# A change to a kernel

A Trainium2 kernel in Tile. Each change is traced through the code before it is run; then its result is given, and at the end why.

## The inputs

The reference program's inputs, by name, type and shape:

~~~text
L0_attn_a_x: float32 [8, 512, 256]
L0_attn_a_W_q: float32 [256, 256]
L0_attn_a_W_k: float32 [256, 256]
L0_attn_a_W_v: float32 [256, 256]
L0_attn_b_q_w: float32 [16, 64, 256]
L0_attn_b_q_b: float32 [16, 1, 64]
L0_attn_b_k_w: float32 [16, 64, 256]
L0_attn_b_k_b: float32 [16, 1, 64]
L0_attn_b_v_w: float32 [16, 64, 256]
L0_attn_b_v_b: float32 [16, 1, 64]
L0_attn_b_l_w: float32 [256, 1024]
L0_attn_b_l_b: float32 [1, 256]
L0_ffn_W_r: float32 [256, 256]
L0_ffn_W_k: float32 [256, 256]
L0_ffn_W_v: float32 [256, 256]
L0_ffn_mu_r: float32 [256]
L0_ffn_mu_k: float32 [256]
~~~

## The kernel

This version passes the check below.

~~~python
from contextlib import ExitStack
import concourse.bass as bass
import concourse.tile as tile
from concourse import mybir
from concourse._compat import with_exitstack
from concourse.masks import make_identity
F32 = mybir.dt.float32
AF = mybir.ActivationFunctionType
ALU = mybir.AluOpType
AX = mybir.AxisListType
P = 128
B, S, D = 8, 512, 256
H, HD = 16, 64
NT = S // P
KC = D // P
NP = H // 2
HS = S // 2
LN_EPS = 1e-5
NORM_EPS = 1e-12
BANK = 1.72
FFN = 1.1 + 6 * BANK
FAST = BANK / 2
BANKS = 4
X_LANDS = 12.0
PASS = {"T": 0.3, "A": 0.1, "V": 0.1, "G": 0.1}
class Steps:
    def __init__(self, gen, due, lead):
        self.gen, self.due, self.rank = gen, due, due - lead
        self.advance(None)
    def advance(self, end):
        try:
            step = self.gen.send(end)
        except StopIteration:
            self.live = False
            return
        self.live = True
        self.on, self.cost, self.ready = step[:3]
        self.gate = step[3] if len(step) > 3 else -1
        self.mark = step[4] if len(step) > 4 else None
class Order:
    def __init__(self):
        self.free = {"T": 0.0, "A": 0.0, "V": 0.0, "G": 0.0}
        self.chains, self.period, self.spent = [], -1, 0.0
        self.marks = {None: 0.0}
        self.banks, self.current = [], None
    @property
    def now(self):
        return self.free["T"]
    def add(self, gen, due, lead=0):
        self.chains.append(Steps(gen, due, lead))
    def place(self, on, us, ready):
        self.free[on] = max(self.free[on], ready) + us
        return self.free[on] + PASS[on]
    def take(self):
        while not self.vacant():
            self.run(self.banks[-BANKS])
        self.banks.append(self.current)
    def give(self):
        self.banks = [None if c is self.current else c for c in self.banks]
    def vacant(self):
        return len(self.banks) < BANKS or self.banks[-BANKS] is None
    def start(self, c):
        return max(c.ready, self.free[c.on], self.marks[c.mark])
    def run(self, c):
        if c.on == "T":
            self.spent += c.cost
        end = self.place(c.on, c.cost, max(c.ready, self.marks[c.mark]))
        outer, self.current = self.current, c
        c.advance(end)
        self.current = outer
        if not c.live:
            self.chains.remove(c)
    def able(self, most=99.0):
        return [
            c for c in self.chains
            if c.mark in self.marks and c.gate <= self.period
            and (c.on != "T" or c.cost <= most and self.vacant())
        ]
    def first(self, a):
        c = min(a, key=self.start)
        same = [d for d in a if d.on == c.on and self.start(d) <= self.start(c) + 0.4]
        return min(same, key=lambda d: (d not in self.banks, d.rank))
    def fill(self, budget=0.0, slack=1.0):
        begin = self.spent
        late = {"V": slack, "A": slack, "G": slack + 2.0}
        while True:
            a = [
                c for c in self.able(2 * (budget - (self.spent - begin)))
                if (self.start(c) <= self.now + 0.2 if c.on == "T"
                    else self.start(c) + c.cost <= self.now + late[c.on])
            ]
            if not a:
                return
            self.run(self.first(a))
    def until(self, period):
        while any(c.due <= period for c in self.chains):
            self.run(self.first(self.able()))
    def finish(self):
        self.period = 10**6
        while self.chains:
            self.run(self.first(self.able()))
@with_exitstack
def kernel_body(ctx: ExitStack, tc: tile.TileContext, a: dict, out: bass.AP):
    nc = tc.nc
    const = ctx.enter_context(tc.tile_pool(name="const", bufs=1))
    res = ctx.enter_context(tc.tile_pool(name="res", bufs=4))
    one = ctx.enter_context(tc.tile_pool(name="one", bufs=1))
    two = ctx.enter_context(tc.tile_pool(name="two", bufs=2))
    small = ctx.enter_context(tc.tile_pool(name="small", bufs=8))
    epool = ctx.enter_context(tc.tile_pool(name="epool", bufs=6))
    cpool = ctx.enter_context(tc.tile_pool(name="cpool", bufs=6))
    heads = ctx.enter_context(tc.tile_pool(name="heads", bufs=3))
    parts = ctx.enter_context(tc.tile_pool(name="parts", bufs=2))
    ps_sc = ctx.enter_context(tc.tile_pool(name="ps_sc", bufs=2, space=bass.MemoryType.PSUM))
    ps_mm = ctx.enter_context(tc.tile_pool(name="ps_mm", bufs=BANKS, space=bass.MemoryType.PSUM))
    ctx.enter_context(tc.manual_schedule())
    order = Order()
    x, asked = {}, {}
    def load_x(b, queues=None):
        x[b] = res.tile([P, NT, D], F32, tag="x", name=f"x_{b}")
        asked[b] = order.now
        rows = a["x"][b].rearrange("(t p) d -> p t d", p=P)
        if queues is None:
            nc.sync.dma_start(out=x[b], in_=rows)
        else:
            for t in range(NT):
                queues[t % len(queues)].dma_start(out=x[b][:, t, :], in_=rows[:, t, :])
            asked[b] -= X_LANDS
    def weight(name, shape, queue):
        t = const.tile(shape, F32, tag=name, name=name)
        queue.dma_start(out=t, in_=a[name])
        return t
    load_x(0, [nc.sync, nc.scalar])
    wkv = const.tile([P, KC, 2 * D], F32, tag="wkv", name="wkv")
    for kc in range(KC):
        (nc.sync, nc.scalar)[kc].dma_start(out=wkv[:, kc, :], in_=a["wkv"][:, kc, :])
    load_x(1)
    wq = weight("wq", [P, KC, D], nc.scalar)
    mu = weight("mu", [P, 2, KC], nc.gpsimd)
    fk = weight("fk", [P, KC, D], nc.sync)
    fr = weight("fr", [P, KC, D], nc.scalar)
    fv = weight("fv", [P, KC, D], nc.sync)
    ident = const.tile([P, P], F32, tag="ident", name="ident")
    make_identity(nc, ident)
    neg_half = const.tile([P, 4], F32, tag="neg_half", name="neg_half")
    nc.gpsimd.memset(neg_half, -0.5)
    mean_s = const.tile([P, P], F32, tag="mean_s", name="mean_s")
    nc.gpsimd.memset(mean_s, 1.0 / S)
    bias = const.tile([P, 2, NP], F32, tag="bias", name="bias")
    nc.gpsimd.dma_start(out=bias[:, 0, :], in_=a["qb"])
    nc.gpsimd.dma_start(out=bias[:, 1, :], in_=a["kb"])
    aq = weight("aq", [P, KC, H * HD], nc.sync)
    ak = weight("ak", [P, KC, H * HD], nc.scalar)
    av = weight("av", [P, KC, H * HD], nc.sync)
    vb = const.tile([P, H * HD], F32, tag="vb", name="vb")
    lb = const.tile([P, 1, D], F32, tag="lb", name="lb")
    dbias = const.tile([P, 2, NP // 2], F32, tag="dbias", name="dbias")
    dvb = const.tile([P, 2, 2 * P], F32, tag="dvb", name="dvb")
    nc.gpsimd.dma_start(out=vb, in_=a["vb"].partition_broadcast(P))
    nc.gpsimd.dma_start(out=lb[:, 0, :], in_=a["lb"].partition_broadcast(P))
    def bank(name):
        order.take()
        return ps_mm.tile([P, 512], F32, tag="mm", name=name)
    sets = {}
    def buffers(own):
        if own not in sets:
            s = {
                n: one.tile([P, 2, 512], F32, tag=f"{n}{own}", name=f"{n}{own}")
                for n in ("xn", "xr", "xk")
            }
            s["ka"], s["r"] = s["xn"], s["xk"]
            s["xp"] = one.tile([P, 2, KC, HS + 1], F32, tag=f"xp{own}", name=f"xp{own}")
            nc.gpsimd.memset(s["xp"][:, 0, :, 0:1], 0.0)
            sets[own] = s
        return sets[own]
    def chunks(t, h):
        return t[:, h, :].rearrange("p (k s) -> p k s", k=KC)
    def tiles(t, h):
        return t[:, h, :].rearrange("p (t d) -> p t d", t=2)
    def normed_t(src, name, s, h, dst, ready, gate=-1):
        ready = yield "V", 1.15, ready
        mv = small.tile([P, 2, 2], F32, tag="mv", name=f"mv_{name}_{h}")
        for u in range(2):
            st = small.tile([P, 6], F32, tag="st", name=f"st_{name}_{h}_{u}")
            nc.vector.bn_stats(st, src[:, 2 * h + u, :])
            nc.vector.bn_aggr(mv[:, u, :], st)
        ready = yield "G", 0.95, ready
        rstd = small.tile([P, 2], F32, tag="rstd", name=f"rstd_{name}_{h}")
        nc.gpsimd.tensor_scalar(rstd, mv[:, :, 1], LN_EPS, 1.0, ALU.add, ALU.mult)
        nc.gpsimd.tensor_tensor(rstd, rstd, neg_half[:, :2], ALU.pow)
        ready = yield "V", 0.72, ready
        xn = tiles(s["xn"], h)
        for u in range(2):
            nc.vector.tensor_scalar(
                xn[:, u, :], src[:, 2 * h + u, :], mv[:, u, 0:1], rstd[:, u : u + 1],
                ALU.subtract, ALU.mult,
            )
        ready = yield "T", 0.55, ready, gate
        ps = bank(f"tr_{name}_{h}").rearrange("p (k s) -> p k s", k=KC)
        for kc in range(KC):
            for u in range(2):
                nc.tensor.transpose(
                    ps[:, kc, u * P : (u + 1) * P], xn[:, u, kc * P : (kc + 1) * P], ident
                )
        ready = yield "A", 0.65, ready
        to = dst()
        if h == 0 and to is None:
            nc.scalar.copy(s["xp"][:, 1, :, 0:1], ps[:, :, HS - 1 : HS])
        if to is None:
            to = s["xp"][:, h, :, 1:]
        nc.scalar.copy(to, ps)
        order.give()
        order.marks[name, h] = ready
        return ready
    def rows(name, lhs, rhs):
        ps = bank(name)
        n = len(lhs)
        for u in range(2):
            for i in range(n):
                nc.tensor.matmul(
                    ps[:, u * D : (u + 1) * D],
                    lhsT=lhs[i][:, u * P : (u + 1) * P],
                    rhs=rhs[i],
                    start=(i == 0),
                    stop=(i == n - 1),
                )
        return ps
    def chunks_of(w):
        return [w[:, kc, :] for kc in range(KC)]
    def half_of(xb, h):
        return xb[:, 2 * h : 2 * h + 2, :].rearrange("p t d -> p (t d)")
    def ffn(xb, name, s, h, ready, add_on):
        ready = yield from normed_t(xb, name, s, h, lambda: None, ready)
        ready = yield "G", 1.05, ready, -1, (name, 0)
        xp = s["xp"][:, h]
        xr, xk = chunks(s["xr"], h), chunks(s["xk"], h)
        nc.gpsimd.tensor_tensor(xr, xp[:, :, 1:], xp[:, :, :HS], ALU.subtract)
        for i, dst in ((1, xk), (0, xr)):
            ready = yield "V", 0.84, ready
            for kc in range(KC):
                nc.vector.scalar_tensor_tensor(
                    dst[:, kc, :], xr[:, kc, :], mu[:, i, kc : kc + 1], xp[:, kc, :HS],
                    ALU.mult, ALU.add,
                )
            if i == 1:
                mixed = ready
        done = yield "T", BANK, mixed
        ps = bank(f"k_{name}_{h}")
        for dc in range(KC):
            for kc in range(KC):
                nc.tensor.matmul(
                    ps[:, dc * HS : (dc + 1) * HS], lhsT=fk[:, kc, dc * P : (dc + 1) * P],
                    rhs=xk[:, kc, :], start=(kc == 0), stop=(kc == KC - 1),
                )
        done = yield "A", 0.6, done
        ka, r = s["ka"][:, h, :], s["r"][:, h, :]
        nc.scalar.activation(ka, ps, AF.Relu)
        squared = yield "V", 0.7, done
        nc.vector.scalar_tensor_tensor(ka, ps, 0.5, ka, ALU.mult, ALU.mult)
        order.give()
        ready = yield "T", BANK, ready
        ps = rows(f"r_{name}_{h}", chunks_of(xr), chunks_of(fr))
        yield "A", 0.6, ready
        nc.scalar.activation(r, ps, AF.Tanh, scale=0.5)
        order.give()
        ready = yield "T", BANK, squared
        ps = rows(f"o_{name}_{h}", chunks_of(chunks(s["ka"], h)), chunks_of(fv))
        ready = yield "V", 0.7, ready
        nc.vector.scalar_tensor_tensor(r, r, 1.0, ps, ALU.add, ALU.mult)
        order.give()
        return (yield from add_to(xb, h, r, ready, add_on))
    def add_to(xb, h, r, ready, add_on):
        ready = yield *(("V", 0.7) if add_on is nc.vector else ("G", 1.3)), ready
        xt = half_of(xb, h)
        add_on.tensor_tensor(xt, xt, r, ALU.add)
        return ready
    xta, vh, fronts = {}, {}, set()
    halves, means = {}, {}
    def both(key):
        halves[key] = halves.get(key, 0) + 1
        return halves[key] == 2
    def add_front(b):
        if b < B and (b < 2 or b - 1 in fronts) and b in x:
            for h in range(2):
                order.add(linear(b, h), *due_of(b))
    def due_of(b):
        return (-1 if b == 0 else NP * b - 4), NP
    def adder(b):
        return nc.vector if b < 2 else nc.gpsimd
    def power(dst, src, b, h, i, ready):
        ready = yield "G", 0.95, ready
        nc.gpsimd.tensor_scalar(dst, src, NORM_EPS**2, 1.0, ALU.max, ALU.mult)
        nc.gpsimd.tensor_tensor(dst, dst, neg_half[:, :2], ALU.pow)
        return ready
    def linear(b, h):
        xb, s = x[b], buffers(b == 1)
        ready = yield from normed_t(
            xb, f"a{b}", s, h, lambda: s["xp"][:, h, :, 1:], asked[b] + X_LANDS
        )
        xt, kv = s["xp"][:, h, :, 1:], tiles(s["ka"], h)
        ss = small.tile([P, 2], F32, tag="ss", name=f"ssk_{b}_{h}")
        arrived = ready
        for u in range(2):
            ready = yield "T", BANK, arrived
            ps = bank(f"kv_{b}_{h}_{u}")
            for kc in range(KC):
                nc.tensor.matmul(
                    ps, lhsT=xt[:, kc, u * P : (u + 1) * P], rhs=wkv[:, kc, :],
                    start=(kc == 0), stop=(kc == KC - 1),
                )
            ready = yield "A", 0.96, ready
            vs = two.tile([P, D], F32, tag="av", name=f"av_{b}_{h}_{u}")
            nc.scalar.copy(vs, ps[:, D:])
            sq = one.tile([P, D], F32, tag="sq", name=f"sqk_{b}_{h}_{u}")
            nc.scalar.activation(sq, ps[:, :D], AF.Square, accum_out=ss[:, u : u + 1])
            if u == 1:
                order.add(queries(b, h), *due_of(b))
            ready = yield "V", 0.42, ready
            nc.vector.tensor_mul(kv[:, u, :], ps[:, :D], vs)
            order.give()
        rn = small.tile([P, 2], F32, tag="rn", name=f"rnk_{b}_{h}")
        ready = yield from power(rn, ss, b, h, 0, ready)
        for u in range(2):
            ready = yield "V", 0.45, ready
            if b not in means:
                means[b] = kv[:, u, :]
                nc.vector.tensor_scalar(means[b], kv[:, u, :], rn[:, u : u + 1], None, ALU.mult)
            else:
                nc.vector.scalar_tensor_tensor(
                    means[b], kv[:, u, :], rn[:, u : u + 1], means[b], ALU.mult, ALU.add
                )
        if both(f"a{b}"):
            order.add(mean(b, ready), *due_of(b))
    def queries(b, h):
        s = buffers(b == 1)
        xt = s["xp"][:, h, :, 1:]
        ready = yield "T", BANK, order.marks[f"a{b}", h]
        ps = rows(f"q_{b}_{h}", chunks_of(xt), chunks_of(wq))
        ready = yield "A", 1.8, ready
        ss = small.tile([P, 2], F32, tag="ss", name=f"ssq_{b}_{h}")
        for u in range(2):
            sq = one.tile([P, D], F32, tag="sq", name=f"sqq_{b}_{h}_{u}")
            nc.scalar.activation(
                sq, ps[:, u * D : (u + 1) * D], AF.Square, accum_out=ss[:, u : u + 1]
            )
        nc.scalar.copy(s["r"][:, h, :], ps)
        order.give()
        rn = small.tile([P, 2], F32, tag="rnq", name=f"rnq_{b}_{h}")
        ready = yield from power(rn, ss, b, h, 1, ready)
        halves[b, h] = rn
        order.marks["q", b, h] = ready
    def mean(b, ready):
        ready = yield "T", 0.43, ready
        ps = bank(f"gf_{b}")
        nc.tensor.matmul(ps[:, :D], lhsT=mean_s, rhs=means[b], start=True, stop=True)
        ready = yield "A", 0.4, ready
        gf = one.tile([P, D], F32, tag="gf", name=f"gf_{b}")
        nc.scalar.copy(gf, ps[:, :D])
        order.give()
        for h in range(2):
            order.add(front(b, h, gf, ready), *due_of(b))
    def front(b, h, gf, ready):
        xb, s = x[b], buffers(b == 1)
        ready = yield "V", 0.84, ready, -1, ("q", b, h)
        rn, qs = halves[b, h], tiles(s["r"], h)
        for u in range(2):
            nc.vector.scalar_tensor_tensor(
                qs[:, u, :], qs[:, u, :], rn[:, u : u + 1], gf, ALU.mult, ALU.mult
            )
        ready = yield from add_to(xb, h, s["r"][:, h, :], ready, adder(b))
        ready = yield from ffn(xb, f"f{b}", s, h, ready, adder(b))
        def to():
            if b not in xta:
                xta[b] = two.tile([P, KC, S], F32, tag="xta", name=f"xta_{b}")
            return xta[b][:, :, h * HS : (h + 1) * HS]
        ready = yield from normed_t(xb, f"n{b}", s, h, to, ready, NP * (b - 1) - 3)
        if not both(f"f{b}"):
            if b == 0:
                order.add(values(0, 0), 0)
        else:
            if b:
                order.add(sums_of_rows(b, ready), NP * b - 3)
            fronts.add(b)
            if b:
                add_front(b + 1)
        yield "G", 1.3, ready
        xh = xb[:, 2 * h : 2 * h + 2, :]
        nc.gpsimd.tensor_tensor(xh, xh, lb.to_broadcast([P, 2, D]), ALU.add)
    xts, blocks = {}, {}
    def sums_of_weights(w, tag, split):
        s = const.tile([P, 3, H * HD // 2], F32, tag=tag, name=tag)
        blocks[tag] = s
        v = [split(w[:, kc, :]) for kc in range(KC)]
        (a11, a21), (a12, a22) = v
        s1, s2, s4 = (s[:, i, :].rearrange("p (g c) -> p g c", g=a11.shape[1]) for i in range(3))
        for dst, x0, x1, op in (
            (s1, a21, a22, ALU.add), (s2, s1, a11, ALU.subtract), (s4, a12, s2, ALU.subtract),
            (a21, a11, a21, ALU.subtract),
        ):
            ready = yield "G", 1.3, 0.0
            nc.gpsimd.tensor_tensor(dst, x0, x1, op)
        order.marks[tag] = ready
    def sums_of_rows(b, ready):
        (b11, b12), (b21, b22) = (
            (xta[b][:, kc, :HS], xta[b][:, kc, HS:]) for kc in range(KC)
        )
        for i in range(4):
            ready = yield "G", 0.7, ready, NP * (b - 1) + 5
            if i == 0:
                t = xts[b] = one.tile([P, 3, HS], F32, tag="xts", name=f"xts_{b}")
            dst, x0, x1 = (
                (t[:, 1, :], b22, b12), (b12, b12, b11), (t[:, 0, :], b22, b12),
                (t[:, 2, :], b21, t[:, 0, :]),
            )[i]
            nc.gpsimd.tensor_tensor(dst, x0, x1, ALU.subtract)
        order.marks["xts", b] = ready
    def blocks_of_rows(b):
        t = xts[b]
        return [
            xta[b][:, 0, :HS], xta[b][:, 1, :HS], xta[b][:, 1, HS:], t[:, 2, :],
            xta[b][:, 0, HS:], t[:, 0, :], t[:, 1, :],
        ]
    def blocks_of_weights(w, sums, split, g):
        n = split(w[:, 0, :])[0].shape[2]
        (a11, s3), (a12, a22) = (
            [v[:, g, :] for v in split(w[:, kc, :])] for kc in range(KC)
        )
        s1, s2, s4 = (sums[:, i, g * n : (g + 1) * n] for i in range(3))
        return [a11, a12, s4, a22, s1, s2, s3]
    def seven(name, mul, c, begin, join):
        (c11, c12), (c21, c22) = c
        def product(n):
            ready = yield "T", FAST, 0.0
            ps = bank(f"m{n}_{name}")
            mul(ps, n - 1)
            return ps.rearrange("p (u s) -> p u s", u=2), ready
        ps, ready = yield from product(1)
        u1 = yield from begin(ps, c11, ready)
        ps, ready = yield from product(6)
        u2 = yield "V", 0.7, max(ready, u1)
        nc.vector.tensor_tensor(c12, ps, c11, ALU.add)
        order.give()
        ps, ready = yield from product(2)
        p2 = yield "A", 0.6, ready
        a2 = parts.tile([P, 2, HS], F32, tag="part", name=f"part_{name}")
        nc.scalar.copy(a2, ps)
        order.give()
        ps, ready = yield from product(7)
        u3 = yield from join(ps, c21, c12, max(ready, u2))
        ps, ready = yield from product(5)
        ready = yield "A", 0.6, ready
        nc.scalar.copy(c22, ps)
        order.give()
        u4 = yield "G", 1.3, max(ready, u3)
        nc.gpsimd.tensor_tensor(c12, c12, c22, ALU.add)
        u7 = yield "G", 1.3, u4
        nc.gpsimd.tensor_tensor(c22, c22, c21, ALU.add)
        ps, ready = yield from product(3)
        yield "V", 0.7, max(ready, u4)
        nc.vector.tensor_tensor(c12, ps, c12, ALU.add)
        order.give()
        ps, ready = yield from product(4)
        yield "V", 0.7, max(ready, u7)
        nc.vector.tensor_tensor(c21, ps, c21, ALU.add)
        order.give()
        yield "G", 1.3, p2
        nc.gpsimd.tensor_tensor(c11, c11, a2, ALU.add)
    def split_pairs(w):
        v = w.rearrange("p (g i c) -> p g i c", i=2, c=P)
        return v[:, :, 0, :], v[:, :, 1, :]
    def split_values(w):
        v = w.rearrange("p (g i c) -> p g i c", i=2, c=2 * P)
        return v[:, :, 0, :], v[:, :, 1, :]
    def project_pairs(g):
        b, p = divmod(g, NP)
        lhs = [
            blocks_of_weights(w, blocks[tag], split_pairs, p // 2)
            for w, tag in ((aq, "sums_q"), (ak, "sums_k"))
        ]
        rhs = blocks_of_rows(b)
        for i in range(2):
            qk[g + i] = heads.tile([P, 2, S], F32, tag="qk", name=f"qk_{g + i}")
        def mul(ps, n):
            for w in range(2):
                nc.tensor.matmul(
                    ps[:, w * HS : (w + 1) * HS], lhsT=lhs[w][n], rhs=rhs[n],
                    start=True, stop=True,
                )
        def begin(ps, dst, ready):
            ready = yield "A", 0.82, ready
            for w in range(2):
                nc.scalar.activation(
                    dst[:, w, :], ps[:, w, :], AF.Identity, bias=bias[:, w, p : p + 1]
                )
            order.give()
            return ready
        def join(ps, dst, part, ready):
            ready = yield "V", 0.84, ready
            for w in range(2):
                nc.vector.scalar_tensor_tensor(
                    dst[:, w, :], ps[:, w, :], dbias[:, w, p // 2 : p // 2 + 1], part[:, w, :],
                    ALU.add, ALU.add,
                )
            order.give()
            return ready
        c = [[qk[g + i][:, :, j * HS : (j + 1) * HS] for j in range(2)] for i in range(2)]
        yield from seven(f"qk_{g}", mul, c, begin, join)
    def values_fast(b, half):
        rhs = blocks_of_weights(av, blocks["sums_v"], split_values, half)
        lhs = blocks_of_rows(b)
        v = vh[b, half] = one.tile([P, NT, 512], F32, tag=f"v{half}", name=f"v_{b}_{half}")
        def mul(ps, n):
            for u in range(2):
                nc.tensor.matmul(
                    ps[:, u * HS : (u + 1) * HS], lhsT=lhs[n][:, u * P : (u + 1) * P],
                    rhs=rhs[n], start=True, stop=True,
                )
        def spread(row):
            return row.unsqueeze(1).to_broadcast([P, 2, 256])
        def begin(ps, dst, ready):
            ready = yield "V", 0.7, ready
            nc.vector.tensor_tensor(
                dst, ps, spread(vb[:, half * 512 : half * 512 + 256]), ALU.add
            )
            order.give()
            return ready
        def join(ps, dst, part, ready):
            ready = yield "V", 0.7, ready
            nc.vector.tensor_tensor(dst, ps, spread(dvb[:, half, :]), ALU.add)
            order.give()
            ready = yield "G", 1.3, ready
            nc.gpsimd.tensor_tensor(dst, dst, part, ALU.add)
            return ready
        c = [
            [v[:, 2 * j : 2 * j + 2, i * 256 : (i + 1) * 256] for j in range(2)] for i in range(2)
        ]
        yield from seven(f"v_{b}_{half}", mul, c, begin, join)
    def values(b, half):
        cols = slice(half * 512, half * 512 + 512)
        for t in range(NT):
            done = yield "T", BANK, 0.0, -1, (f"n{b}", t // 2)
            if t == 0:
                vh[b, half] = one.tile([P, NT, 512], F32, tag=f"v{half}", name=f"v_{b}_{half}")
            ps = bank(f"v_{b}_{half}_{t}")
            for kc in range(KC):
                nc.tensor.matmul(
                    ps, lhsT=xta[b][:, kc, t * P : (t + 1) * P], rhs=av[:, kc, cols],
                    start=(kc == 0), stop=(kc == KC - 1),
                )
            if t == NT - 1:
                order.add(sums_of_rows(b, done), 0)
            yield "V", 0.7, done
            nc.vector.tensor_tensor(vh[b, half][:, t, :], ps, vb[:, cols], ALU.add)
            order.give()
        for w, tag, split in (
            (aq, "sums_q", split_pairs), (ak, "sums_k", split_pairs), (av, "sums_v", split_values)
        ):
            order.add(sums_of_weights(w, tag, split), 2 if w is av else 1)
    ctxt = {}
    def project_out(b, half):
        pairs = range(half * NP // 2, (half + 1) * NP // 2)
        lead = 2 * NP * (b == B - 1)
        for tp in range(NT // 2):
            ready = yield "T", 2 * BANK, 0.0, NP * b + 4 + 4 * half
            ps = rows(
                f"y_{b}_{half}_{tp}",
                [ctxt[b, p][:, tp * HS : (tp + 1) * HS] for p in pairs],
                [al[:, p, :] for p in pairs],
            )
            ready = yield "V", 0.7, ready
            xt = half_of(x[b], tp)
            nc.vector.tensor_tensor(xt, ps, xt, ALU.add)
            order.give()
            if half == 1:
                order.add(tail(b, tp, ready), NP * (b + 2) + 1, lead)
        if half == 0:
            order.add(project_out(b, 1), NP * b + 10, lead)
    def tail(b, h, ready):
        last = b == B - 1
        add_on = nc.vector if last else nc.gpsimd
        yield from ffn(x[b], f"g{b}", buffers(not last), h, ready, add_on)
        ts = slice(2 * h, 2 * h + 2)
        rows_out = out[b].rearrange("(t p) d -> p t d", p=P)
        nc.sync.dma_start(out=rows_out[:, ts, :], in_=x[b][:, ts, :])
        if both(f"g{b}") and b + 4 < B:
            load_x(b + 4)
            add_front(b + 4)
    qk, es, sums, vsc = {}, {}, {}, {}
    def project(g, which):
        b, p = divmod(g, NP)
        w = (aq, ak)[which]
        if g not in qk:
            qk[g] = heads.tile([P, 2, S], F32, tag="qk", name=f"qk_{g}")
        dst = qk[g][:, which, :]
        ps = bank(f"qk_{g}_{which}")
        for kc in range(KC):
            nc.tensor.matmul(
                ps, lhsT=w[:, kc, p * P : (p + 1) * P], rhs=xta[b][:, kc, :],
                start=(kc == 0), stop=(kc == KC - 1),
            )
        at = bias[:, which, p : p + 1]
        if which == 1:
            nc.vector.tensor_scalar(dst, ps, at, None, ALU.add)
        else:
            nc.scalar.activation(dst, ps, AF.Identity, bias=at)
        order.place("AV"[which], 0.75, order.place("T", BANK, 0.0))
    def scores(g, c):
        qt, kt = qk[g][:, 0, :], qk[g][:, 1, :]
        if c == 0:
            sums[g] = small.tile([P, NT, 2], F32, tag="sums", name=f"sums_{g}")
        ps = ps_sc.tile([P, 2, S], F32, tag="sc", name=f"sc_{g}_{c}")
        for m in range(2):
            keys = slice(c * P + m * HD, c * P + (m + 1) * HD)
            for j in range(2):
                hs = slice(j * HD, (j + 1) * HD)
                nc.tensor.matmul(
                    ps[m * HD : (m + 1) * HD, j, :], lhsT=kt[hs, keys], rhs=qt[hs, :],
                    start=True, stop=True,
                )
        nm = small.tile([P, 2], F32, tag="nm", name=f"nm_{g}_{c}")
        nc.vector.tensor_reduce(nm, ps, AX.X, ALU.max, negate=True)
        e = epool.tile([P, 2, S], F32, tag="e", name=f"e_{g}_{c}")
        for j in range(2):
            nc.scalar.activation(
                e[:, j, :], ps[:, j, :], AF.Exp, bias=nm[:, j : j + 1],
                accum_out=sums[g][:, c, j : j + 1],
            )
        es[g, c] = e
        return order.place("A", 1.36, order.place("V", 1.22, order.place("T", 0.86, 0.0)))
    def scale_v(g, ready):
        b, p = divmod(g, NP)
        ready = yield "V", 0.2, ready
        rs = small.tile([P, NT, 2], F32, tag="rs", name=f"rs_{g}")
        nc.vector.reciprocal(rs, sums[g])
        yield "G", 1.05, ready
        vs = vsc[g] = two.tile([P, NT, 2, HD], F32, tag="vs", name=f"vs_{g}")
        cols = slice((p % 4) * P, (p % 4 + 1) * P)
        nc.gpsimd.tensor_tensor(
            vs,
            vh[b, p // 4][:, :, cols].rearrange("p t (j d) -> p t j d", j=2),
            rs.unsqueeze(3).to_broadcast([P, NT, 2, HD]),
            ALU.mult,
        )
    def context(g):
        cx = [bank(f"cx_{g}_{m}") for m in range(2)]
        for c in range(NT):
            for m in range(2):
                ks = slice(m * HD, (m + 1) * HD)
                for j in range(2):
                    nc.tensor.matmul(
                        cx[m][j * HD : (j + 1) * HD, :], lhsT=vsc[g][ks, c, j, :],
                        rhs=es[g, c][ks, j, :], start=(c == 0), stop=(c == NT - 1),
                    )
        b, p = divmod(g, NP)
        ct = cpool.tile([P, S], F32, tag="ctx", name=f"ctx_{g}")
        nc.scalar.copy(ct, cx[0])
        nc.vector.tensor_tensor(ct, cx[1], ct, ALU.add)
        ctxt[b, p] = ct
        order.place("V", 0.7, order.place("A", 0.6, order.place("T", 3.43, 0.0)))
    G = B * NP
    add_front(0)
    add_front(1)
    order.until(-1)
    al = weight("al", [P, NP, D], nc.sync)
    load_x(2)
    load_x(3)
    add_front(2)
    nc.vector.tensor_scalar(bias[:, 0, :], bias[:, 0, :], HD**-0.5, None, ALU.mult)
    halves_of = bias.rearrange("p w (g i) -> p w g i", i=2)
    nc.vector.tensor_tensor(dbias, halves_of[:, :, :, 1], halves_of[:, :, :, 0], ALU.subtract)
    halves_of = vb.rearrange("p (g i c) -> p g i c", i=2, c=2 * P)
    nc.gpsimd.tensor_tensor(dvb, halves_of[:, :, 1, :], halves_of[:, :, 0, :], ALU.subtract)
    for kc in range(KC):
        nc.scalar.mul(aq[:, kc, :], aq[:, kc, :], HD**-0.5)
    order.place("A", 2.0, 0.0)
    for g in range(2):
        project(g, 0)
        project(g, 1)
    def fast(g):
        b, at = divmod(g + 2, NP)
        if g == 1:
            order.add(project_pairs(2), g)
        elif at % 2 == 0 and g > 0 and b < B:
            order.add(project_pairs(g + 2), g)
        elif g % NP == 3:
            order.add(values_fast(g // NP, 1), g)
        elif g % NP == 7 and g < G - 1:
            order.add(values_fast(g // NP + 1, 0), g)
    total = B * (2.2 + 6 * BANK + 42 * FAST + 0.43 + 8 * BANK + 2 * FFN) - 4 * BANK - 2 * FFN
    total -= 6 * FAST
    for g in range(G + 1):
        order.period = g
        if g % NP == 4 and g < G:
            order.add(project_out(g // NP, 0), g + 2)
        if g < G:
            scores(g, 0)
            scores(g, 1)
            order.fill(3.4, 6.0) if g == 0 else order.fill(0, 4.0)
        if g > 0:
            context(g - 1)
            order.fill()
        if g < G:
            scores(g, 2)
            ready = scores(g, 3)
            order.fill(0, 3.0)
            share = (total - order.spent) / (G - g)
            begin = order.spent
            order.add(scale_v(g, ready), g)
            fast(g)
            order.until(g)
            if g < G - 1:
                order.fill(share - (order.spent - begin))
            else:
                order.fill(order.free["G"] - order.now, 4.0)
    order.finish()
def kernel(**inputs):
    import numpy as np
    import concourse.bacc as bacc
    from concourse.bass_utils import run_bass_kernel_spmd
    i = {k: np.asarray(v) for k, v in inputs.items()}
    def chunks(w):
        return np.ascontiguousarray(w.reshape(-1, P, w.shape[1]).transpose(1, 0, 2))
    def per_row(v):
        return np.ascontiguousarray(v.reshape(-1, P).T)
    A, F, T = "L0_attn_a_", "L0_ffn_", "L0_attn_b_"
    heads = {k: i[T + k + "_w"].reshape(H * HD, D).T for k in "qkv"}
    arrays = {
        "x": np.ascontiguousarray(i[A + "x"]),
        "wkv": chunks(np.concatenate([i[A + "W_k"].T, i[A + "W_v"].T], axis=1)),
        "wq": chunks(i[A + "W_q"].T),
        "fr": chunks(i[F + "W_r"].T),
        "fk": chunks(i[F + "W_k"].T),
        "fv": chunks(i[F + "W_v"].T),
        "mu": np.ascontiguousarray(
            np.stack([per_row(i[F + "mu_r"]), per_row(i[F + "mu_k"])], axis=1)
        ),
        "aq": chunks(heads["q"]),
        "ak": chunks(heads["k"]),
        "av": chunks(heads["v"]),
        "qb": per_row(i[T + "q_b"]),
        "kb": per_row(i[T + "k_b"]),
        "vb": np.ascontiguousarray(i[T + "v_b"].reshape(-1)),
        "al": chunks(i[T + "l_w"].T),
        "lb": np.ascontiguousarray(i[T + "l_b"].reshape(-1)),
    }
    nc = bacc.Bacc("TRN2", target_bir_lowering=False, num_devices=1)
    args = {
        k: nc.dram_tensor(f"in_{k}", v.shape, mybir.dt.from_np(v.dtype), kind="ExternalInput").ap()
        for k, v in arrays.items()
    }
    out = nc.dram_tensor("out_0", (B, S, D), F32, kind="ExternalOutput").ap()
    with tile.TileContext(nc) as tc:
        kernel_body(tc, args, out)
    r = run_bass_kernel_spmd(nc, [{f"in_{k}": v for k, v in arrays.items()}], core_ids=[0])
    return r.results[0]["out_0"]
~~~

## The check

Each version is built for the chip and then run in the instruction-level simulator with its race detector on. The run must end, and the outputs must be finite and agree with the reference within bounds. A version can fail by a data race, a semaphore race, a deadlock, NaN or inf, wrong values, a read of memory that it has not written, or a refusal by the build. The simulator fills memory that was never written with NaN and refuses most reads of bytes that still belong to an earlier tile. Tile gives a tile its slot at its first write; tiles of one tag take their slots in the order in which the code first writes them, while other ready work may be reordered; a deadlock over slots is found when the kernel is built.

## Change 1, to the kernel above

~~~diff
--- before.py
+++ after.py
@@ -427,10 +427,10 @@
         )
         s1, s2, s4 = (sums[:, i, g * n : (g + 1) * n] for i in range(3))
         return [a11, a12, s4, a22, s1, s2, s3]
-    def seven(name, mul, c, begin, join):
+    def seven(name, sums, mul, c, begin, join):
         (c11, c12), (c21, c22) = c
         def product(n):
-            ready = yield "T", FAST, 0.0
+            ready = yield "T", FAST, 0.0, -1, sums
             ps = bank(f"m{n}_{name}")
             mul(ps, n - 1)
             return ps.rearrange("p (u s) -> p u s", u=2), ready
@@ -463,8 +463,9 @@
         yield "V", 0.7, max(ready, u7)
         nc.vector.tensor_tensor(c21, ps, c21, ALU.add)
         order.give()
-        yield "G", 1.3, p2
+        ready = yield "G", 1.3, p2
         nc.gpsimd.tensor_tensor(c11, c11, a2, ALU.add)
+        order.marks[name] = ready
     def split_pairs(w):
         v = w.rearrange("p (g i c) -> p g i c", i=2, c=P)
         return v[:, :, 0, :], v[:, :, 1, :]
@@ -504,7 +505,7 @@
             order.give()
             return ready
         c = [[qk[g + i][:, :, j * HS : (j + 1) * HS] for j in range(2)] for i in range(2)]
-        yield from seven(f"qk_{g}", mul, c, begin, join)
+        yield from seven(f"qk_{g}", ("xts", b), mul, c, begin, join)
     def values_fast(b, half):
         rhs = blocks_of_weights(av, blocks["sums_v"], split_values, half)
         lhs = blocks_of_rows(b)
@@ -534,7 +535,7 @@
         c = [
             [v[:, 2 * j : 2 * j + 2, i * 256 : (i + 1) * 256] for j in range(2)] for i in range(2)
         ]
-        yield from seven(f"v_{b}_{half}", mul, c, begin, join)
+        yield from seven(f"v_{b}_{half}", ("xts", b), mul, c, begin, join)
     def values(b, half):
         cols = slice(half * 512, half * 512 + 512)
         for t in range(NT):
@@ -549,9 +550,10 @@
                 )
             if t == NT - 1:
                 order.add(sums_of_rows(b, done), 0)
-            yield "V", 0.7, done
+            ready = yield "V", 0.7, done
             nc.vector.tensor_tensor(vh[b, half][:, t, :], ps, vb[:, cols], ALU.add)
             order.give()
+        order.marks[f"v_{b}_{half}"] = ready
         for w, tag, split in (
             (aq, "sums_q", split_pairs), (ak, "sums_k", split_pairs), (av, "sums_v", split_values)
         ):
@@ -632,7 +634,7 @@
         ready = yield "V", 0.2, ready
         rs = small.tile([P, NT, 2], F32, tag="rs", name=f"rs_{g}")
         nc.vector.reciprocal(rs, sums[g])
-        yield "G", 1.05, ready
+        yield "G", 1.05, ready, -1, f"v_{b}_{p // 4}"
         vs = vsc[g] = two.tile([P, NT, 2, HD], F32, tag="vs", name=f"vs_{g}")
         cols = slice((p % 4) * P, (p % 4 + 1) * P)
         nc.gpsimd.tensor_tensor(
@@ -678,14 +680,13 @@
         project(g, 1)
     def fast(g):
         b, at = divmod(g + 2, NP)
-        if g == 1:
-            order.add(project_pairs(2), g)
-        elif at % 2 == 0 and g > 0 and b < B:
-            order.add(project_pairs(g + 2), g)
-        elif g % NP == 3:
-            order.add(values_fast(g // NP, 1), g)
-        elif g % NP == 7 and g < G - 1:
-            order.add(values_fast(g // NP + 1, 0), g)
+        if at % 2 == 0 and b < B and g >= 0:
+            order.add(project_pairs(g + 2), g + 1)
+        b, at = divmod(g, NP)
+        if at == 2:
+            order.add(values_fast(b, 1), g + 2)
+        elif at == 6 and b < B - 1:
+            order.add(values_fast(b + 1, 0), g + 2)
     total = B * (2.2 + 6 * BANK + 42 * FAST + 0.43 + 8 * BANK + 2 * FFN) - 4 * BANK - 2 * FFN
     total -= 6 * FAST
     for g in range(G + 1):
~~~

### Trace

1. The diff, hunk by hunk.
   - `seven` gains `sums`. Each `product` yield now has gate -1 and mark `sums`. It touches PSUM tag `mm` and the T order.
   - The last G step of `seven` records `order.marks[name]`.
   - `project_pairs` and `values_fast` both pass `("xts", b)`.
   - `values` records `order.marks["v_0_0"]` after its last V step.
   - `scale_v` waits on mark `v_{b}_{p // 4}` before it writes tag `vs`.
   - `fast` adds `project_pairs(g + 2)` at every even g from 0, due g+1. `values_fast` moves from g%8 = 3 and 7 to 2 and 6, due g+2. Tags `qk`, `v0`, `v1` and `xts` are affected.

2. Are marks dependencies of the chip? `able` and `start` use them only while Python chooses the emission order. They add no semaphore. They decide whether the code emits a writer before its reader, so a missing mark can put a read ahead of the write that gives it data.

3. Is `scale_v` mark-safe? For p = 0..3 of b = 0, `values` sets `v_0_0`. For (0,1), `values_fast(0, 1)` is added at g=2 with due 4, and `scale_v(4)` has due 4, so `until(4)` can run both. For (1,0) the add is at g=6 with due 8, when `scale_v(8)` is due. For b=7, `at == 6` adds nothing, and half 1 came at g=58. The names match (`f"v_{b}_{half}"`), and every such mark gets set.

4. Do the v tiles overlap? `v_1_0` can be written from g=6; the last reader of `v_0_0` is `scale_v(3)`, forced by `until(3)`. `v_1_1` can be written from g=10; the last reader of `v_0_1` is `scale_v(7)`. Those single slots are free in code order.

5. Do the three `qk` slots suffice? At g=4, `scores(4, 3)` precedes `fast(4)`. Live tiles are then qk_5, qk_6 and qk_7, exactly three. `until(5)` ends the pair before `scores(6, 0)`. At g=0 the tiles are qk_1, qk_2 and qk_3, also three. At g=62, b is 8 and nothing is added. The slot count closes.

6. Who writes the weight sums before the new first read? `project_pairs(2)` is now added in `fast(0)`, formerly in `fast(1)`. Its stationary operands come from `[a11, a12, s4, a22, s1, s2, s3]` for both sums_q and sums_k. Product 6 uses index 5, s2. Product 7 uses s3, which is a21 after `(a21, a11, a21, ALU.subtract)` in place. Product 5 uses s1 and product 3 uses s4. All are written by `sums_of_weights` on G, s1, s2 and s4 in a `const.tile` that nothing else fills.

7. Does the new mark cover them? The mark passed is `("xts", b)`, set by `sums_of_rows`. The weight chains set `order.marks[tag]`, that is `"sums_q"` and `"sums_k"`, and no yield names those. Nothing makes a product wait for a weight sum.

8. Does due order cover them? Both weight chains have due 1, and the new pair also has due 1. `until(0)` forces only due 0: `values`, `sums_of_rows(0)` and `scale_v(0)`. So order rests on the modelled times.
   The weight chains are added at the end of `values(0, 0)`. The G queue then has four row sums (4 × 0.7 = 2.8), the scaling (1.05) and eight q/k weight sums (8 × 1.3 = 10.4). Equal-rank chains are taken in list order, q before k, so s2 of k is the sixth weight step: 7.8 of G work after the rank-0 work.

9. How soon does product 6 follow product 1? Once xts is marked, product 1 costs FAST = 0.86. `begin` costs 0.82 on A, with passes of 0.3 and 0.1 around it. The product 6 yield has ready 0.0, so it is able as soon as the A step is emitted, about 1 to 2 after product 1. `fill(share ...)` in period 0 and `until(1)` both admit it. Could the weight sums have finished before `fast(0)`? The fills before that point look only a few microseconds past `now`, and `values` finishes around there; 10.4 of G work does not fit. In the former placement a whole period, with both scores and `context(0)`, lay between.

10. Follow the read. Product 6 executes `lhsT=lhs[1][5]`, columns of sums_k index 1, while its `tensor_tensor` is emitted later. In code order that read has no producer, so no read-after-write dependency can make PE wait for GPSIMD. The bytes were never written. Product 7 may likewise read unmodified a21, which alone would give wrong values.

11. Do the dictionaries exist at the add? `Steps.__init__` advances the generator, so `blocks["sums_q"]` and `xts[0]` are looked up inside `fast(0)`. `values(0, 0)` needs four T steps; `fill(3.4, 6.0)` allows about two, and `until(-1)` may have run others. Whether all four precede `fast(0)` depends on the model's clock, which cannot be fully formed here. If not, Python stops with a missing key.

12. The single `xts` slot. `sums_of_rows(1)` has gate 5 and due 5. `project_pairs(6)`, which reads xts_0 in products 6, 7 and 4, was due 4 and is now due 5. Its chain takes roughly 10 or more, because `u4` and `u7` on G sit before product 3, against a share near 10.7 with lower-rank front chains competing. If product 4 slips into period 5, the first write of xts_1 is emitted on G before the last read of xts_0. G then waits for a PE read, while later PE work may wait for G. That is a possible slot deadlock in seven batches.

13. Operand legality: no new engine operation or dtype appears, and the GPSIMD steps still touch SBUF only, as the Trainium skill's PSUM page demands. PSUM still holds 4 `mm` banks plus 2 × 2 `sc` banks, 8 in all.

14. Weighing. The missing mark on the weight sums is met first, in period 0 or 1, and follows on nearly every timing in which the add succeeds. The xts overlap depends on later fills but would be found while building. A missing key is a third possibility. The likeliest forecast is a read of sums_k before anything wrote it, with deadlock the main rival.

Verdict before the run: it reads memory that it has not written, or goes out of bounds (chance of passing: 9 in 100).

### Result

The version deadlocked.

~~~text
DeadlockException: Deadlock detected!
Tile xts_1_1221 (needed by I-1222, InstTensorTensor from kernel.py::415) is waiting for a slot of tag 'xts' of pool 'one' (bufs=1); all of that tag's slots are held by xts_0_585.
If the tiles on a line above must be live at the same time, raise bufs= for their tag or give some of them another tag.
  line 753, in kernel: with tile.TileContext(nc) as tc:
~~~

## Trying a fix

Step 12 found it: `xts_1_1221`, needed by I-1222 at line 415, lacks the one slot, held by `xts_0_585`. Since `project_pairs(6)` is now due 5, a repair must order its last read first. Steps 6 to 10 expose unmarked weight sums; `xta_2` at gate 5 shares the slip.

~~~diff
--- before.py
+++ after.py
@@ -374,5 +374,5 @@
                 xta[b] = two.tile([P, KC, S], F32, tag="xta", name=f"xta_{b}")
             return xta[b][:, :, h * HS : (h + 1) * HS]
-        ready = yield from normed_t(xb, f"n{b}", s, h, to, ready, NP * (b - 1) - 3)
+        ready = yield from normed_t(xb, f"n{b}", s, h, to, ready, NP * (b - 1) - 2)
         if not both(f"f{b}"):
             if b == 0:
@@ -406,5 +406,6 @@
         )
         for i in range(4):
-            ready = yield "G", 0.7, ready, NP * (b - 1) + 5
+            last = f"qk_{NP * b - 2}" if b else None
+            ready = yield "G", 0.7, ready, NP * (b - 1) + 5, last
             if i == 0:
                 t = xts[b] = one.tile([P, 3, HS], F32, tag="xts", name=f"xts_{b}")
@@ -506,4 +507,6 @@
             return ready
         c = [[qk[g + i][:, :, j * HS : (j + 1) * HS] for j in range(2)] for i in range(2)]
+        for tag in ("sums_q", "sums_k"):
+            yield "T", 0.0, 0.0, -1, tag
         yield from seven(f"qk_{g}", ("xts", b), mul, c, begin, join)
     def values_fast(b, half):
@@ -536,4 +539,5 @@
             [v[:, 2 * j : 2 * j + 2, i * 256 : (i + 1) * 256] for j in range(2)] for i in range(2)
         ]
+        yield "T", 0.0, 0.0, -1, "sums_v"
         yield from seven(f"v_{b}_{half}", ("xts", b), mul, c, begin, join)
     def values(b, half):
~~~

Mark `qk_6` is set after all seven products of the last pair, so `xts_1` is written after every reader of `xts_0`, and `until(5)` still finishes both. The next `xta` now starts in period 6, after those reads. The zero-cost steps put the weight sums before the products. The waits shift the modelled order; another tile of a shared tag, such as `part`, could still meet a slot deadlock. A pass is more likely than not. Chance of passing: 72 in 100.

The patched version passed the check.

The patched version builds and passes, not run on a chip. It cures the slot wait. It gives up overlapping the next row sums with the pair's end, and waits slightly longer than needed: `order.marks[name]` is set after the final Pool step, so a mark set right after product 4 would do. The weight-sum steps and the `normed_t` gate were not tested alone, so their need is not proven.

## Why change 1 failed

The code's pool line decides the case: `one` has `bufs=1` and `manual_schedule` fixes each engine's order, so the first write of `xts_1` has to be emitted after the last read of the tile before it if that read, or PE work ahead of it, waits for later G work. Its gate, `NP * (b - 1) + 5`, is 5. In the passing kernel `fast(4)` gave the pair due `g` = 4, so `until(4)` emitted that read before the gate opened. No mark guarded it.

On a chip. The build stops while the instructions are being ordered, so no program exists and nothing reaches a chip.

The trace in hindsight. Step 12 found the mechanism with the right products, gate and dues, but left it at "If product 4 slips into period 5" and step 14 ranked it second. Against due 5, a gate of 5 leaves nothing that keeps product 4 out of period 5, while the old due of 4 did; that comparison of two printed numbers deserved first rank. Step 12 also passed over the `normed_t` gate, 5 for b = 2, where `xta_2` takes the slot of `xta_0`, still read by the same pair. The patched version moves that gate to 6, but no run shows that it was needed. Its share "near 10.7" is too high: `total` comes to about 650.5, and at least 31 of it is spent on the front chains and `values` of batch 0 before `fast(1)`, so the share in periods 4 and 5 is at most about 10.5. The case does not turn on this number.

Steps 8 to 10 leaned on modelled times that were never summed up to `fast(0)`. The missing mark is real: no yield names `"sums_q"` or `"sums_k"`. Whether the failing version reads too early was not shown, because the build stopped first, and the patched version, which adds those waits, does not settle it. Step 14's "nearly every timing" had no support, and it placed a simulator fault ahead of one found in the build. Step 11's missing key did not occur: the build reached the ordering of a fully traced body.

To carry over. When a change postpones a chain's due period, compare the new due with the gate of every chain that first writes the next tile of a tag the postponed chain still reads. If the gate is no later than the due, no mark orders the write after the last read, and the tag has no spare slot, rank a slot deadlock in the build ahead of faults that need the simulator.
